# A change to a kernel

A Trainium2 kernel in raw Bass. Each change is traced through the code before it is run; then its result is given, and at the end why.

## The inputs

From the reference program:

~~~python
kernel_name = 'mk_seq_postln_d4_jaxref_r4_6b13e6'
~~~

The reference program's inputs, by name, type and shape:

~~~text
L0_attn_x: float32 [2, 1024, 1024]
L0_attn_Wqk_w: float32 [256, 1024]
L0_attn_Wqk_b: float32 [256]
L0_attn_Wv_w: float32 [128, 1024]
L0_attn_Wv_b: float32 [128]
L0_attn_Wo_w: float32 [1024, 128]
L0_attn_Wo_b: float32 [1024]
L0_ffn_up: float32 [16, 64, 256]
L0_ffn_down: float32 [16, 256, 64]
L0_ffn_perm: int32 [1024]
L1_attn_conv_w: float32 [3, 1024, 768]
L1_attn_conv_b: float32 [768]
L1_attn_wq: float32 [256, 16, 64]
L1_attn_bq: float32 [16, 64]
L1_attn_wk: float32 [256, 16, 64]
L1_attn_bk: float32 [16, 64]
L1_attn_wv: float32 [256, 16, 64]
L1_attn_bv: float32 [16, 64]
L1_attn_wo: float32 [16, 64, 256]
L1_attn_bo: float32 [256]
L1_attn_proj_w: float32 [256, 1024]
L1_attn_proj_b: float32 [1024]
L1_ffn_weight: float32 [1024, 1024]
L1_ffn_bias: float32 [1024]
L1_ffn_gate_w: float32 [8, 1024]
L1_ffn_in_channel_scale: float32 [8, 1024]
L1_ffn_out_channel_scale: float32 [8, 1024]
L2_attn_in_proj_w: float32 [1024, 4096]
L2_attn_conv_w: float32 [2048, 4]
L2_attn_conv_b: float32 [2048]
L2_attn_x_proj_w: float32 [96, 2048]
L2_attn_dt_proj_w: float32 [2048, 64]
L2_attn_dt_bias: float32 [2048]
L2_attn_A_log: float32 [2048, 16]
L2_attn_D_param: float32 [2048]
L2_attn_out_proj_w: float32 [1024, 2048]
L2_attn_dt_ln_w: float32 [64]
L2_attn_B_ln_w: float32 [16]
L2_attn_C_ln_w: float32 [16]
L2_ffn_w_packed: int32 [1024, 512]
L2_ffn_w_scales: float32 [1024, 8]
L2_ffn_perm: int32 [1024]
L2_ffn_bias: float32 [1024]
L3_attn_Wqkv: float32 [1024, 768]
L3_attn_bqkv: float32 [768]
L3_attn_Wo: float32 [256, 1024]
L3_attn_bo: float32 [1024]
L3_ffn_base_W: float32 [1024, 1024]
L3_ffn_base_b: float32 [1024]
L3_ffn_router_W: float32 [15, 1024]
L3_ffn_router_b: float32 [15]
L3_ffn_A: float32 [8, 16, 1024]
L3_ffn_B: float32 [8, 1024, 16]
L3_ffn_expert_map: int32 [15]
~~~

## The kernel

This version passes the check below. Parts that the changes do not touch are left out, as marked.

~~~python
import numpy as np
import concourse.bass as bass
from concourse import mybir
from contextlib import ExitStack
F32 = mybir.dt.float32
F32R = mybir.dt.float32r
I32 = mybir.dt.int32
U32 = mybir.dt.uint32
ACT = mybir.ActivationFunctionType
ALU = mybir.AluOpType
AX = mybir.AxisListType
P = 128
D = 1024
KT = D // P
BATCH, SEQ = 2, 1024
T = BATCH * SEQ
NT = 512
CHUNKS = T // NT
PAD = 1
def cols(X, c, shift=0):
    per = SEQ // NT
    at = PAD + (c % per) * NT + shift
    return X[:, :, c // per, at:at + NT]
class Stage:
# ... lines 25 to 33 left out
    def sb(self, name, shape, dt=F32):
        return self.ctx.enter_context(self.nc.sbuf_tensor(f"{self.name}_{name}", shape, dt))
    def ps(self, name, shape):
        return self.ctx.enter_context(self.nc.psum_tensor(f"{self.name}_{name}", shape, F32))
    def sem(self, name):
        self.sems.append(self.nc.alloc_semaphore(f"{self.name}_{name}"))
        return self.sems[-1]
# ... lines 41 to 46 left out
        self.eng, self.sem, self.n = eng, sem, 0
# ... lines 48 to 53 left out
        self.s, self.K = s, K
# ... lines 55 to 61 left out
        self.summed = s.sem("ln_summed")
# ... lines 63 to 108 left out
        sb = lambda n, s: ctx.enter_context(nc.sbuf_tensor(n, s, F32))
        self.X = sb("state", [P, KT, BATCH, PAD + SEQ + PAD])
# ... lines 111 to 113 left out
        self.ident = sb("ident", [P, P])
# ... lines 115 to 136 left out
    def __init__(self, s, K, acc=ACC):
        self.s, self.K, self.ln, self.ACC = s, K, LayerNorm(s, K), acc
# ... lines 139 to 227 left out
class L0Attn:
    def __init__(self, nc, K, w):
        self.nc, self.K, self.w = nc, K, w
    def project(self, s, o):
        nc, K, w = self.nc, self.K, self.w
# ... lines 233 to 238 left out
        idx_in, b_in = s.sem("idx_in"), s.sem("b_in")
        idx2_ok = s.sem("idx2_ok")
        w_in = [s.sem(f"w_in{k}") for k in range(KT)]
# ... lines 242 to 309 left out
    def attend(self, s, o):
        nc, K, w = self.nc, self.K, self.w
# ... lines 312 to 317 left out
        Kk = s.sb("K", [P, G, SEQ], F32R)
# ... lines 319 to 325 left out
        S = s.ps("S", [P, 2, SEQ])
        st = s.ps("st", [P, 2, NT])
# ... lines 328 to 338 left out
        with nc.Block() as block:
# ... lines 340 to 420 left out
            def _(t):
                t.wait_ge(sel_ok, 2)
                for n, (b, g) in enumerate(steps):
                    for c in range(NST):
                        h = g * G + c // 2
                        at = b * SEQ + (c % 2) * NT
# ... lines 427 to 486 left out
        self.rows = s.sb("rows", [P, KT, GROUPS * P + 1])
# ... lines 488 to 555 left out
        super().__init__(s, K, acc=2)
# ... lines 557 to 614 left out
def unpermute(nc, K, w, scratch):
    with Stage(nc, "unperm") as s:
# ... lines 617 to 620 left out
        back = s.sem("back")
        with nc.Block() as block:
# ... lines 623 to 635 left out
            def _(e):
                e.dma_start(idx[:, :], w["perm"]).then_inc(idx_in, 16)
                rows = scratch.rearrange("(k p b) t -> b p k t", p=P, b=BATCH)
# ... lines 639 to 642 left out
def l0_ffn(nc, K, w):
    with Stage(nc, "l0ffn") as s:
        L0Ffn(s, K, w).run(nc)
    scratch = nc.dram_tensor("l0_state_rows", (D * BATCH, SEQ), F32, kind="Internal").ap()
# ... lines 647 to 652 left out
BHEADS, DH = 16, 64
HW = BHEADS * DH
BLK = 128
UNIT = 256
MASKED = -1.0e9
def conv(nc, K, w, qkv):
    M = 3 * W3 // P
    with Stage(nc, "l1conv") as s:
# ... lines 661 to 663 left out
        w_in = [s.sem(f"w_in{j}") for j in range(2)]
        b_in = s.sem("b_in")
# ... lines 666 to 696 left out
def block_attention(nc, K, w, qkv):
    UNITS = T // UNIT
    HH = 8
    STEPS = UNIT // BLK * (BHEADS // HH)
    place = [(h % 2) * (HH // 2) + h // 2 for h in range(HH)]
    with Stage(nc, "l1att") as s:
# ... lines 703 to 711 left out
        S = s.sb("S", [P, 2, HH, BLK])
# ... lines 713 to 718 left out
        w_in = s.sem("w_in")
# ... lines 720 to 729 left out
        with nc.Block() as block:
# ... lines 731 to 741 left out
            def _(t):
# ... lines 743 to 759 left out
                for u in range(UNITS):
                    at = u * UNIT
# ... lines 762 to 822 left out
            def _(a):
                a.wait_ge(w_in, 16 * 8)
                n_pj = 0
                def evac(dst, width, bias=None):
                    nonlocal n_pj
                    a.wait_ge(pj_ready, n_pj + 1)
                    src = pj[:, n_pj % 3, 0:width]
# ... lines 830 to 861 left out
class L1Proj(DenseLN):
# ... lines 863 to 867 left out
        self.w_in, self.b_in = s.sem("w_in"), s.sem("b_in")
    def sync(self, e):
        e.dma_start(self.W[:, :, :], self.w["proj_w"]).then_inc(self.w_in, 16)
        e.dma_start(self.b[:, :], self.w["proj_b"]).then_inc(self.b_in, 16)
    def v_start(self, v):
        v.wait_ge(self.b_in, 16)
    def t_start(self, t):
        t.wait_ge(self.w_in, 16)
# ... lines 876 to 898 left out
class Router:
    def __init__(self, s, K, E, rT_used, top=None):
        self.s, self.K, self.E, self.top = s, K, E, top
        self.gate = s.sb("gate", [P, KT, E])
# ... lines 903 to 909 left out
        self.ps = s.ps("router", [P, NT])
# ... lines 911 to 944 left out
    def a_exp(self, a, j):
        a.wait_ge(self.shifted, j + 1)
        a.activation(self.p[:, :, :], self.p[:, :, :], ACT.Exp).then_inc(self.exped, 1)
    def v_probs(self, v, j, link):
# ... lines 949 to 953 left out
        if not self.top:
            v.tensor_tensor(self.kept[:, :, :], self.p[:, :, :], r, ALU.mult).then_inc(self.probs, 1)
# ... lines 956 to 997 left out
class L1Ffn(DenseLN):
    E = 8
    def __init__(self, s, K, w):
        super().__init__(s, K, acc=2)
# ... lines 1002 to 1009 left out
        self.w_in = [s.sem(f"w_in{k}") for k in range(KT)]
# ... lines 1011 to 1016 left out
    def sync(self, e):
        e.dma_start(self.r.gate[:, :, :], self.w["gate"]).then_inc(self.r.gate_in, 16)
# ... lines 1019 to 1022 left out
        for k in range(KT):
            e.dma_start(self.W[:, k, :], self.w["weight_T"][k * P:(k + 1) * P, :]).then_inc(self.w_in[k], 16)
    def gpsimd(self, g):
        self.r.g_zero(g, self.chan[:, :, :])
    def a_start(self, a):
        self.r.a_exp(a, 0)
        for k in range(KT):
            a.wait_ge(self.w_in[k], 16)
# ... lines 1031 to 1044 left out
    def v_before(self, v, i):
# ... lines 1046 to 1048 left out
        for m in range(KT):
            v.wait_ge(self.insc, i * KT + m + 1)
            v.tensor_tensor(self.xs[:, m, :], x[:, m, :], self.scaleps[:, 0, :], ALU.mult).then_inc(self.xs_ok, 1)
# ... lines 1052 to 1065 left out
    def a_os(self, a, i, m):
# ... lines 1067 to 1070 left out
        a.activation(self.os[:, n % 2, :], self.scaleps[:, 1, :], ACT.Copy).then_inc(self.os_ok, 1)
# ... lines 1072 to 1099 left out
    return dict(gate=fm(i['L1_ffn_gate_w'].T), bias=i['L1_ffn_bias'].reshape(8,128).T, in_channel=i['L1_ffn_in_channel_scale'],
        out_channel=i['L1_ffn_out_channel_scale'], weight_T=i['L1_ffn_weight'].T)
class L3Ffn(DenseLN):
    N, E, R = 15, 8, 16
    SCALING = 2.0
    def __init__(self, s, K, w):
        super().__init__(s, K, acc=2)
# ... lines 1107 to 1109 left out
        self.A = s.sb("A", [P, KT, P])
# ... lines 1111 to 1118 left out
        self.loraps = s.ps("loraps", [P, 2, NT])
        self.w_in = [s.sem(f"w_in{k}") for k in range(KT)]
# ... lines 1121 to 1128 left out
    def sync(self, e):
        e.dma_start(self.r.gate[:, :, :], self.w["router"]).then_inc(self.r.gate_in, 16)
        e.dma_start(self.r.gate_b[:, :], self.w["router_b"].to_broadcast([P, self.N])).then_inc(self.r.gate_in, 16)
        e.dma_start(self.b[:, :], self.w["base_b"]).then_inc(self.small_in, 16)
        e.dma_start(self.map_i[:, :], self.w["expert_map"]).then_inc(self.small_in, 16)
        e.dma_start(self.A[:, :, :], self.w["A"]).then_inc(self.ab_in, 16)
        e.dma_start(self.B[:, :], self.w["B"]).then_inc(self.ab_in, 16)
        for k in range(KT):
            e.dma_start(self.W[:, k, :], self.w["base_T"][k * P:(k + 1) * P, :]).then_inc(self.w_in[k], 16)
# ... lines 1138 to 1155 left out
    def t_before(self, t, i):
# ... lines 1157 to 1161 left out
        x = cols(self.K.X, i)
        for k in range(KT):
            last = t.matmul(self.loraps[:, 1, :], self.A[:, k, :], x[:, k, :], start=k == 0, stop=k == KT - 1)
        last.then_inc(self.h, 1)
    def a_before(self, a, i):
# ... lines 1167 to 1169 left out
        a.activation(self.w_er[:, :], self.loraps[:, 0, :], ACT.Copy, scale=self.SCALING).then_inc(self.er_ok, 1)
# ... lines 1171 to 1173 left out
    def v_before(self, v, i):
# ... lines 1175 to 1178 left out
        v.tensor_tensor(self.hw[:, i % 2, :], self.loraps[:, 1, :], self.w_er[:, :], ALU.mult).then_inc(self.hw_ok, 1)
    def t_tile(self, t, i, m, acc):
        x = cols(self.K.X, i)
        for k in range(KT):
            if i == m == 0:
                t.wait_ge(self.w_in[k], 16)
# ... lines 1185 to 1188 left out
    def v_tile(self, v, i, m, acc, z, x):
        return v.scalar_tensor_tensor(z, acc, self.b[:, m:m + 1], x, ALU.add, ALU.add)
# ... lines 1191 to 1205 left out
def host_l3ffn(i):
    return dict(router=fm(i['L3_ffn_router_W'].T), router_b=i['L3_ffn_router_b'].reshape(1,15), base_b=i['L3_ffn_base_b'].reshape(8,128).T,
        expert_map=i['L3_ffn_expert_map'].reshape(15,1), A=fm(i['L3_ffn_A'].reshape(128,1024).T), B=i['L3_ffn_B'].transpose(0,2,1).reshape(128,1024),
        base_T=i['L3_ffn_base_W'].T)
DIN = 2048
CT = DIN // P
NS = 16
R = 64
TAP = 4
B_AT, C_AT = 64, 96
NG = 4
GR = NS // NG
def l2_inproj(nc, K, w, xc_dram, ssm_dram):
    with Stage(nc, "l2in") as s:
# ... lines 1220 to 1230 left out
        acc = s.ps("acc", [P, 4, NT])
        ssm = s.ps("ssm", [P, CHUNKS, NT])
        w_in = [s.sem(f"w_in{j}") for j in range(2)]
# ... lines 1234 to 1240 left out
        with nc.Block() as block:
            @block.sync
            def _(e):
                for j in range(2):
                    e.dma_start(W[:, j], w["in_x"][j]).then_inc(w_in[j], 16)
                for dst, name in ((cw, "conv_w"), (cb, "conv_b"), (lnw, "ln_w"), (Wx, "x_proj")):
                    e.dma_start(dst[:], w[name]).then_inc(small_in, 16)
                for ct in range(CT):
                    if ct + 2 < CT:
                        e.wait_ge(acc_ready, CHUNKS * (ct + 1))
                        e.dma_start(W[:, ct % 2], w["in_x"][ct + 2]).then_inc(w_in[ct % 2], 16)
# ... lines 1252 to 1254 left out
                e.dma_start(ssm_dram.rearrange("p (c t) -> p c t", t=NT), sq[:, :, :]).then_inc(ssm_out, 16)
# ... lines 1256 to 1259 left out
            def _(g):
# ... lines 1261 to 1267 left out
                g.memset(meanw[B_AT:B_AT + 32, B_AT:B_AT + NS], 1.0 / NS).then_inc(meanw_ok, 1)
                g.wait_ge(meanw_ok, 3)
                g.memset(meanw[C_AT:C_AT + 32, C_AT:C_AT + NS], 1.0 / NS).then_inc(meanw_ok, 1)
            @block.tensor
            def _(t):
                def project(ct):
                    t.wait_ge(silu_ok, ct + 1)
                    for i in range(CHUNKS):
                        b, h = divmod(i, SEQ // NT)
# ... lines 1277 to 1279 left out
                for ct in range(CT):
                    t.wait_ge(w_in[ct % 2], 16 * (ct // 2 + 1))
                    for i in range(CHUNKS):
# ... lines 1283 to 1285 left out
                        x = cols(K.X, i)
# ... lines 1287 to 1298 left out
            def _(a):
                a.wait_ge(small_in, 64)
                a.wait_ge(pad_ok, 2)
                def silu(ct):
# ... lines 1303 to 1306 left out
                    a.activation(xc[:, ct % 2], cv[:, :, :], ACT.Silu).then_inc(silu_ok, 1)
                for ct in range(CT):
                    for i in range(CHUNKS):
                        n = ct * CHUNKS + i
                        b, h = divmod(i, SEQ // NT)
# ... lines 1312 to 1314 left out
                        at = TAP - 1 + h * NT
                        a.activation(xp[:, ct % 2, b, at:at + NT], acc[:, n % 4, :], ACT.Copy).then_inc(xp_ok, 1)
# ... lines 1317 to 1326 left out
            def _(v):
                link = Chain(v, order).link
                v.wait_ge(small_in, 64)
                for ct in range(CT):
                    v.wait_ge(xp_ok, (ct + 1) * CHUNKS)
                    if ct:
                        v.wait_ge(silu_ok, ct)
                    x = xp[:, ct % 2]
                    link(v.tensor_scalar(cv[:, :, :], x[:, :, 0:SEQ], cw[:, ct, 0:1], cb[:, ct:ct + 1], ALU.mult, ALU.add))
                    for j in range(1, TAP):
                        ins = v.scalar_tensor_tensor(cv[:, :, :], x[:, :, j:j + SEQ], cw[:, ct, j:j + 1], cv[:, :, :], ALU.mult, ALU.add)
                        if j < TAP - 1:
                            link(ins)
                    ins.then_inc(conved, 1)
                v.wait_ge(std_ok, CHUNKS)
                link(v.reciprocal(rs[:, :, :], rs[:, :, :]))
                v.scalar_tensor_tensor(sq[:, :, :], ssm[:, :, :], lnw[:, 0:1], rs[:, :, :], ALU.mult, ALU.mult).then_inc(ssm_ok, 1)
# ... lines 1344 to 1353 stand in the diff
        Wdt = s.sb("Wdt", [P, 2, P])
        A = s.sb("A", [P, CT, NS])
        dtb = s.sb("dtb", [P, CT])
        Dp = s.sb("Dp", [P, CT])
        carry = s.sb("carry", [P, CT, NS])
        ssm = s.sb("ssm", [P, 2, NT])
        xc = s.sb("xc", [P, 3, NT])
        dt = s.sb("dt", [P, 2, NT])
        dtx = s.sb("dtx", [P, NT])
        dtxT = s.sb("dtxT", [P, 2, BLKS, P])
        zs = s.sb("zs", [P, 2, NT])
        u = s.sb("u", [P, NT])
# ... lines 1366 to 1428 stand in the diff
                    if q:
                        e.wait_ge(y_ok, q)
                        p = q - 1
# ... lines 1432 to 1443 stand in the diff
                for j in range(2):
                    e.wait_ge(y_out[j], 16 * ITEMS // 2)
            @block.tensor
# ... lines 1447 to 1472 stand in the diff
                def turn_low(c):
                    t.wait_ge(ssm_in[c % 2], 16 * (c // 2 + 1))
                    if c:
                        t.wait_ge(dtxT_ok, c * CT)
                    for b in range(BLKS):
                        last = t.transpose(tr[:, b, :], ssm[:, c % 2, b * P:(b + 1) * P], K.ident[:, :])
# ... lines 1479 to 1525 stand in the diff
            def _(a):
                a.wait_ge(small_in, 48)
                a.activation(A[:, :, :], A[:, :, :], ACT.Exp).then_inc(a_ok, 1)
                def pre(q):
                    ct = q % CT
                    a.wait_ge(dt_ready, q + 1)
                    if q:
                        a.wait_ge(lr_ok, q)
                        a.wait_ge(c_ok, 2 * q)
                    a.activation(u[:, :], dtp[:, :], ACT.Abs, bias=dtb[:, ct:ct + 1]).then_inc(absd, 1)
                    a.activation(r[:, :], dtp[:, :], ACT.Relu, bias=dtb[:, ct:ct + 1]).then_inc(r_ok, 1)
                    a.wait_ge(absd, q + 1)
                    a.activation(u[:, :], u[:, :], ACT.Exp, scale=-1.0).then_inc(u_ok, 1)
                    a.wait_ge(u_ok, q + 1)
                    a.activation(l[:, :], u[:, :], ACT.Ln, bias=K.one[:, :]).then_inc(l_ok, 1)
                def gate(q):
# ... lines 1542 to 1593 stand in the diff
                    g_.wait_ge(l_ok, q + 1)
                    g_.wait_ge(r_ok, q + 1)
                    if q:
                        g_.wait_ge(dt_ok, q)
                    g_.tensor_tensor(l[:, :], l[:, :], r[:, :], ALU.add).then_inc(lr_ok, 1)
                def dtx_(q):
                    g_.wait_ge(dt_ok, q + 1)
# ... lines 1601 to 1630 stand in the diff
                v.wait_ge(a_ok, 1)
                v.tensor_scalar(A[:, :, :], A[:, :, :], -1.0, None, ALU.mult).then_inc(a_ok, 1)
                def pre_c(q):
                    v.wait_ge(u_ok, q + 1)
                    v.wait_ge(r_ok, q + 1)
                    v.tensor_scalar(dtp[:, :], u[:, :], 1.0, -1.0, ALU.add, ALU.add).then_inc(c_ok, 1)
                    v.wait_ge(c_ok, 2 * q + 1)
                    v.tensor_tensor(dtp[:, :], u[:, :], dtp[:, :], ALU.subtract).then_inc(c_ok, 1)
                def pre_dt(q):
                    if q >= 2:
                        v.wait_ge(dA_ok, (q - 1) * NSG)
                        v.wait_ge(dtx_ok, q - 1)
                    v.wait_ge(lr_ok, q + 1)
                    v.wait_ge(c_ok, 2 * q + 2)
                    v.tensor_tensor(dt[:, q % 2, :], l[:, :], dtp[:, :], ALU.add).then_inc(dt_ok, 1)
                def finish(q):
                    ct = q % CT
                    v.wait_ge(summed, (q + 1) * NSG)
                    link(v.scalar_tensor_tensor(yp[:, :], xc[:, q % 3, :], Dp[:, ct:ct + 1], yp[:, :], ALU.mult, ALU.add))
# ... lines 1650 to 1678 stand in the diff
                        pre_c(q + 1)
                    if g == 3 and q + 1 < ITEMS:
                        pre_dt(q + 1)
                finish(ITEMS - 1)
class L2Out(DenseLN):
    def __init__(self, s, K, w, y_dram):
        super().__init__(s, K)
        self.w, self.y_dram = w, y_dram
        self.W = s.sb("W", [P, 2, CT, P])
        self.y = s.sb("y", [P, 2, CT, NT])
        self.w_in = [s.sem(f"w_in{j}") for j in range(2)]
        self.y_in = [s.sem(f"y_in{j}") for j in range(2)]
    def sync(self, e):
        def load_y(i):
            e.dma_start(self.y[:, i % 2], self.y_dram[:, :, i * NT:(i + 1) * NT].rearrange("k p t -> p k t")).then_inc(self.y_in[i % 2], 16)
        def load_w(n):
            e.dma_start(self.W[:, n % 2], self.w["out_w"][n % KT]).then_inc(self.w_in[n % 2], 16)
# ... lines 1696 to 1705 left out
    def t_tile(self, t, i, m, acc):
        n = i * KT + m
        t.wait_ge(self.w_in[n % 2], 16 * (n // 2 + 1))
# ... lines 1709 to 1713 left out
    def v_tile(self, v, i, m, acc, z, x):
        return v.tensor_tensor(z, acc, x, ALU.add)
def l2_attn(nc, K, w):
    xc_dram = nc.dram_tensor("l2_xc", (CT, P, T), F32, kind="Internal").ap()
    ssm_dram = nc.dram_tensor("l2_ssm", (P, T), F32, kind="Internal").ap()
    y_dram = nc.dram_tensor("l2_y", (CT, P, T), F32, kind="Internal").ap()
    l2_inproj(nc, K, w, xc_dram, ssm_dram)
    l2_scan(nc, K, w, xc_dram, ssm_dram, y_dram)
    with Stage(nc, "l2out") as s:
        L2Out(s, K, w, y_dram).run(nc)
def host_l2attn(i):
# ... lines 1725 to 1727 left out
    xpw[:, :R] = x[:, :R]; xpw[:, B_AT:B_AT + NS] = x[:, R:R + NS]; xpw[:, C_AT:C_AT + NS] = x[:, R + NS:]
    lnw = np.zeros((P, 1), np.float32)
    lnw[:R, 0] = i['L2_attn_dt_ln_w']; lnw[B_AT:B_AT + NS, 0] = i['L2_attn_B_ln_w']; lnw[C_AT:C_AT + NS, 0] = i['L2_attn_C_ln_w']
    dtp = np.zeros((P, DIN), np.float32)
    dtp[:R] = i['L2_attn_dt_proj_w'].T
    tile = lambda a: a.reshape(KT, P, CT, P).transpose(2, 1, 0, 3)
    chan = lambda a: a.reshape(CT, P, -1).transpose(1, 0, 2)
    return dict(in_x=tile(wi[:, :DIN]), in_z=tile(wi[:, DIN:]), conv_w=chan(i['L2_attn_conv_w']), conv_b=chan(i['L2_attn_conv_b'])[..., 0],
        ln_w=lnw, x_proj=chan(xpw), dt_proj=dtp, A_log=chan(i['L2_attn_A_log']), dt_bias=chan(i['L2_attn_dt_bias'])[..., 0],
        D=chan(i['L2_attn_D_param'])[..., 0], out_w=i['L2_attn_out_proj_w'].T.reshape(CT, P, KT, P).transpose(2, 1, 0, 3))
GS = 128
def unpack_l2_weights(nc, w_packed_T, w_scales_T, perm2, scratch):
    HT = D // 2 // P
    with Stage(nc, "unpack") as s:
        packed = s.sb("packed", [P, 2, D], I32)
        scale = s.sb("scale", [P, 2, D])
# ... lines 1744 to 1751 left out
        with nc.Block() as block:
            @block.sync
            def _(e):
                e.dma_start(idx[:, :, :], perm2).then_inc(idx_in, 16)
                for t in range(HT):
# ... lines 1757 to 1759 left out
                    for h in range(2):
                        g = 2 * t + h
                        e.dma_start(scale[64 * h:64 * h + 64, t % 2, :],
                                    w_scales_T[g:g + 1, :].to_broadcast([64, D])).then_inc(loaded[t % 2], 16)
            @block.vector
            def _(v):
                for t in range(HT):
                    v.wait_ge(loaded[t % 2], 48 * (t // 2 + 1))
                    for h in range(2):
# ... lines 1769 to 1776 left out
                        v.scalar_tensor_tensor(w[:, h, :], nib[:, h, :], -8.0, scale[:, t % 2, :], ALU.add, ALU.mult).then_inc(made, 1)
# ... lines 1778 to 1787 left out
class L2Ffn(DenseLN):
    def __init__(self, s, K, w_rows, bias):
# ... lines 1790 to 1793 left out
        self.w_in = [s.sem(f"w_in{k}") for k in range(KT)]
        self.b_in = s.sem("b_in")
    def sync(self, e):
        e.dma_start(self.b[:, :], self.bias).then_inc(self.b_in, 16)
        for k in range(KT):
            e.dma_start(self.W[:, k, :], self.w_rows[k * P:(k + 1) * P, :]).then_inc(self.w_in[k], 16)
    def v_start(self, v):
        v.wait_ge(self.b_in, 16)
    def t_tile(self, t, i, m, acc):
        x = cols(self.K.X, i)
        for k in range(KT):
            if i == m == 0:
                t.wait_ge(self.w_in[k], 16)
            last = t.matmul(acc, self.W[:, k, m * P:(m + 1) * P], x[:, k, :], start=k == 0, stop=k == KT - 1)
        return last
    def v_tile(self, v, i, m, acc, z, x):
        return v.scalar_tensor_tensor(z, acc, self.b[:, m:m + 1], x, ALU.add, ALU.add)
def l2_ffn(nc, K, w):
    scratch = nc.dram_tensor("l2_rows", (D, D), F32, kind="Internal").ap()
# ... lines 1813 to 1821 left out
def l3_project(nc, K, w, qk, vt):
    with Stage(nc, "l3proj") as s:
        W = s.sb("W", [P, KT, 3 * DA])
        b = s.sb("b", [P, 2 * DK])
        acc = s.ps("acc", [P, 4, NT])
        vacc = s.ps("vacc", [P, 2, NT])
        w_in = [s.sem(f"w_in{k}") for k in range(KT)]
        b_in = s.sem("b_in")
        acc_ready, acc_ok, v_ready, v_ok = (s.sem(x) for x in ("acc_ready", "acc_ok", "v_ready", "v_ok"))
        M = 2 * DK
        with nc.Block() as block:
            @block.sync
            def _(e):
                e.dma_start(b[:, :], w["bqk"]).then_inc(b_in, 16)
                for k in range(KT):
                    e.dma_start(W[:, k, :], w["wqkv"][k * P:(k + 1) * P, :]).then_inc(w_in[k], 16)
            @block.tensor
            def _(t):
                for i in range(CHUNKS):
                    x = cols(K.X, i)
                    for m in range(M):
# ... lines 1843 to 1845 left out
                        for k in range(KT):
                            if n == 0:
                                t.wait_ge(w_in[k], 16)
# ... lines 1849 to 1858 left out
            def _(a):
                a.wait_ge(b_in, 16)
# ... lines 1861 to 1870 left out
def l3_attend(nc, K, w, qk, vt, oT):
    with Stage(nc, "l3att") as s:
# ... lines 1873 to 1876 left out
        S = s.ps("S", [P, 2, NT])
        tp = s.ps("tp", [P, QTS, P])
        op = s.ps("op", [P, 2, NT])
# ... lines 1880 to 1885 left out
        with nc.Block() as block:
# ... lines 1887 to 1919 left out
            def _(v):
                link = Chain(v, order).link
                v.wait_ge(bv_in, 16)
                for n in range(N):
# ... lines 1924 to 1928 left out
                    v.tensor_scalar(r[:, 1:2], r[:, 0:1], SC, None, ALU.mult).then_inc(nm, 1)
                    v.wait_ge(exped, n + 1)
                    link(v.reciprocal(r[:, 3:4], r[:, 2:3]))
                    v.tensor_scalar(E[:, n % 2, :], E[:, n % 2, :], r[:, 3:4], None, ALU.mult).then_inc(e_ok, 1)
# ... lines 1933 to 1942 left out
            def _(a):
                def exp(n):
# ... lines 1945 to 1948 left out
                    a.activation(E[:, n % 2, :], S[:, :, :], ACT.Exp, scale=SC, bias=r[:, 1:2], accum_out=r[:, 2:3]).then_inc(exped, 1)
                exp(0)
                for n in range(N):
# ... lines 1952 to 1956 left out
                    a.activation(PT[:, n % 2], tp[:, :, :], ACT.Copy).then_inc(pt_ok, 1)
class L3Out(DenseLN):
    def __init__(self, s, K, w, o):
# ... lines 1960 to 1963 left out
        self.w_in, self.b_in = s.sem("w_in"), s.sem("b_in")
    def sync(self, e):
        e.dma_start(self.W[:, :, :], self.w["wo"]).then_inc(self.w_in, 16)
        e.dma_start(self.b[:, :], self.w["bo"]).then_inc(self.b_in, 16)
    def v_start(self, v):
        v.wait_ge(self.b_in, 16)
    def t_start(self, t):
        t.wait_ge(self.w_in, 16)
# ... lines 1972 to 1992 left out
def store_state(nc, K, out):
    with nc.Block() as block:
        @block.sync
        def _(e):
            rows = out.rearrange("(k p) (b t) -> b p k t", p=P, b=BATCH)
            for b in range(BATCH):
                e.dma_start(rows[b], K.X[:, :, b, PAD:PAD + SEQ]).then_inc(K.out_stored, 16)
# ... lines 2000 to 2003 left out
        K = Consts(nc, ctx)
# ... lines 2005 to 2042 left out
~~~

## The check

Each version is built for the chip and then run in the instruction-level simulator with its race detector on. The run must end, and the outputs must be finite and agree with the reference within bounds. A version can fail by a data race, a semaphore race, a deadlock, NaN or inf, wrong values, a read of memory that it has not written, or a refusal by the build. The simulator fills memory that was never written with NaN and refuses most reads of bytes that still belong to an earlier tile.

## Change 1, to the kernel above

~~~diff
--- before.py
+++ after.py
@@ -1344,10 +1344,17 @@
 SGR = 2
 NSG = NS // SGR
 BLKS = NT // P
+KINDS = "YXYXYXWW"
+Z_POS = 4
 def l2_scan(nc, K, w, xc_dram, ssm_dram, y_dram):
     SLOTS = 7
+    BANKS = 3
+    TURNS = NSG + 1
+    XG = [g for g in range(NSG) if KINDS[g] == "X"]
+    BG = [g for g in range(NSG) if KINDS[g] != "X"]
     with Stage(nc, "l2scan") as s:
-        DB = s.sb("DB", [P, NSG, BLKS, P, SGR])
+        DB = s.sb("DB", [P, len(XG), BLKS, P, SGR])
+        Bb = s.sb("Bb", [P, len(BG), SGR, NT])
         Cb = s.sb("Cb", [P, NS, NT])
         BT = s.sb("BT", [P, BLKS, NS])
         Wz = s.sb("Wz", [P, 2, KT, P])
@@ -1366,63 +1373,104 @@
         l = s.sb("l", [P, NT])
         r = s.sb("r", [P, NT])
         h = s.sb("h", [P, SLOTS, SGR, NT])
-        dBx = s.ps("dBx", [P, 2, NT * SGR])
+        ring = s.ps("ring", [P, BANKS, SGR * NT])
         yp = s.ps("yp", [P, NT])
-        zp = s.ps("zp", [P, NT])
         dtp = s.ps("dtp", [P, NT])
-        tr = s.ps("tr", [P, BLKS, P])
+        tr = dtp[:, :].rearrange("p (b c) -> p b c", b=BLKS)
         small_in = s.sem("small_in")
         a_ok = s.sem("a_ok")
-        w_in = [s.sem(f"w_in{j}") for j in range(2)]
+        wz_in = [s.sem(f"wz_in{j}") for j in range(2)]
+        wdt_in = [s.sem(f"wdt_in{j}") for j in range(2)]
         xc_in = [s.sem(f"xc_in{j}") for j in range(3)]
         ssm_in = [s.sem(f"ssm_in{j}") for j in range(2)]
         c_in = [s.sem(f"c_in{g}") for g in range(NSG)]
+        b_in = [s.sem(f"b_in{g}") for g in BG]
         dt_ready, z_ready = s.sem("dt_ready"), s.sem("z_ready")
         absd, u_ok, l_ok, r_ok = (s.sem(x) for x in ("absd", "u_ok", "l_ok", "r_ok"))
         c_ok, lr_ok, dt_ok, dtx_ok, z_ok = (s.sem(x) for x in ("c_ok", "lr_ok", "dt_ok", "dtx_ok", "z_ok"))
         turned, dtxT_ok = s.sem("turned"), s.sem("dtxT_ok")
         bt_ready, bt_ok = s.sem("bt_ready"), s.sem("bt_ok")
-        db_ok = [s.sem(f"db_ok{g}") for g in range(NSG)]
-        dA_ok, dBx_ok, h_ok, carried, hC_ok, summed = (s.sem(x) for x in ("dA_ok", "dBx_ok", "h_ok", "carried", "hC_ok", "summed"))
+        db_ok = [s.sem(f"db_ok{j}") for j in range(len(XG))]
+        dA_ok, h_ok, summed = s.sem("dA_ok"), s.sem("h_ok"), s.sem("summed")
+        dBx_t, dBx_g = s.sem("dBx_t"), s.sem("dBx_g")
+        hC_v, hC_g = s.sem("hC_v"), s.sem("hC_g")
+        carried_v, carried_g = s.sem("carried_v"), s.sem("carried_g")
         y_ok = s.sem("y_ok")
         y_out = [s.sem(f"y_out{j}") for j in range(2)]
         order = s.sem("order")
         ITEMS = CHUNKS * CT
         STEPS = ITEMS * NSG
         HALVES = SEQ // NT
+        kind = lambda st: KINDS[st % NSG]
         first = lambda q: (q // CT) % HALVES == 0
-        carries = lambda st: min(st, 0) + sum(min(max(st - c * CT * NSG, 0), CT * NSG) for c in range(0, CHUNKS, HALVES))
-        db_inc = lambda g: SGR * BLKS if g % 2 == 0 else 1
-        db_need = lambda c, g: 1 + c * db_inc(g)
+        def upto(kinds, st):
+            q, g = divmod(st + 1, NSG)
+            return q * sum(k in kinds for k in KINDS) + sum(k in kinds for k in KINDS[:g])
+        def carries(kinds, st):
+            q, g = divmod(st + 1, NSG)
+            whole = sum(first(i) for i in range(q))
+            return whole * sum(k in kinds for k in KINDS) + (sum(k in kinds for k in KINDS[:g]) if g and first(q) else 0)
+        def turn_of(st):
+            q, g = divmod(st, NSG)
+            return q * TURNS + g + (g >= Z_POS)
+        def wait_banks(e, turn):
+            if turn < BANKS:
+                return
+            q, at = divmod(turn - BANKS, TURNS)
+            if at == Z_POS:
+                e.wait_ge(z_ok, q + 1)
+                return
+            st = q * NSG + at - (at > Z_POS)
+            if kind(st) == "Y":
+                e.wait_ge(hC_v, upto("Y", st))
+            else:
+                e.wait_ge(h_ok, st + 1)
+        def wait_hC(e, st):
+            if kind(st) == "Y":
+                e.wait_ge(hC_v, upto("Y", st))
+            else:
+                e.wait_ge(hC_g, upto("XW", st))
         with nc.Block() as block:
             @block.sync
             def _(e):
-                def weights(q):
+                def z_weights(q):
+                    if q >= 2:
+                        e.wait_ge(z_ready, q - 1)
+                    e.dma_start(Wz[:, q % 2], w["in_z"][q % CT]).then_inc(wz_in[q % 2], 16)
+                def dt_weights(q):
                     ct = q % CT
                     if q >= 2:
-                        e.wait_ge(z_ready, q - 1)
                         e.wait_ge(dt_ready, q - 1)
-                    e.dma_start(Wz[:, q % 2], w["in_z"][ct]).then_inc(w_in[q % 2], 16)
-                    e.dma_start(Wdt[:, q % 2, :], w["dt_proj"][:, ct * P:(ct + 1) * P]).then_inc(w_in[q % 2], 16)
+                    e.dma_start(Wdt[:, q % 2, :], w["dt_proj"][:, ct * P:(ct + 1) * P]).then_inc(wdt_in[q % 2], 16)
                 def channels(q):
                     c, ct = divmod(q, CT)
                     e.dma_start(xc[:, q % 3, :], xc_dram[ct][:, c * NT:(c + 1) * NT]).then_inc(xc_in[q % 3], 16)
                 def low_rank(c):
                     e.dma_start(ssm[:, c % 2, :], ssm_dram[:, c * NT:(c + 1) * NT]).then_inc(ssm_in[c % 2], 16)
+                def rows(dst, at, c, sem):
+                    src = ssm_dram[at:at + SGR, c * NT:(c + 1) * NT]
+                    e.dma_start(dst, src[None, :, :].to_broadcast([P, SGR, NT])).then_inc(sem, 16)
+                def rows_b(c, g):
+                    if c:
+                        e.wait_ge(dBx_g, upto("YW", (c * CT - 1) * NSG + g))
+                    rows(Bb[:, BG.index(g)], B_AT + g * SGR, c, b_in[BG.index(g)])
                 def rows_c(c, g):
                     if c:
-                        e.wait_ge(hC_ok, (c * CT - 1) * NSG + g + 1)
-                    src = ssm_dram[C_AT + g * SGR:C_AT + (g + 1) * SGR, c * NT:(c + 1) * NT]
-                    e.dma_start(Cb[:, g * SGR:(g + 1) * SGR, :], src[None, :, :].to_broadcast([P, SGR, NT])).then_inc(c_in[g], 16)
+                        wait_hC(e, (c * CT - 1) * NSG + g)
+                    rows(Cb[:, g * SGR:(g + 1) * SGR, :], C_AT + g * SGR, c, c_in[g])
                 low_rank(0)
                 for dst, name in ((A, "A_log"), (dtb, "dt_bias"), (Dp, "D")):
                     e.dma_start(dst[:], w[name]).then_inc(small_in, 16)
-                weights(0)
+                dt_weights(0)
                 channels(0)
+                dt_weights(1)
                 channels(1)
-                weights(1)
                 for g in range(NSG):
+                    if g in BG:
+                        rows_b(0, g)
                     rows_c(0, g)
+                z_weights(0)
+                z_weights(1)
                 low_rank(1)
                 for q in range(ITEMS):
                     c, ct = divmod(q, CT)
@@ -1432,12 +1480,18 @@
                         e.dma_start(y_dram[p % CT][:, p // CT * NT:(p // CT + 1) * NT], zs[:, p % 2, :]).then_inc(y_out[p % 2], 16)
                     if q + 2 < ITEMS:
                         channels(q + 2)
-                        weights(q + 2)
+                        dt_weights(q + 2)
                     if ct == 1 and c and c + 1 < CHUNKS:
                         low_rank(c + 1)
                     if ct == CT - 1 and c + 1 < CHUNKS:
                         for g in range(NSG):
+                            if g in BG:
+                                rows_b(c + 1, g)
                             rows_c(c + 1, g)
+                            if g == NSG // 2 and q + 2 < ITEMS:
+                                z_weights(q + 2)
+                    elif q + 2 < ITEMS:
+                        z_weights(q + 2)
                 e.wait_ge(y_ok, ITEMS)
                 p = ITEMS - 1
                 e.dma_start(y_dram[p % CT][:, p // CT * NT:(p // CT + 1) * NT], zs[:, p % 2, :]).then_inc(y_out[p % 2], 16)
@@ -1447,26 +1501,28 @@
             def _(t):
                 def dt_tile(q):
                     c, ct = divmod(q, CT)
-                    t.wait_ge(w_in[q % 2], 32 * (q // 2 + 1))
+                    t.wait_ge(wdt_in[q % 2], 16 * (q // 2 + 1))
                     if ct == 0:
                         t.wait_ge(ssm_in[c % 2], 16 * (c // 2 + 1))
                     if q:
-                        t.wait_ge(dt_ok, q)
+                        t.wait_ge(dtxT_ok, q)
+                    t.wait_ge(bt_ok, (q - 1) // CT + 1 if q else 1)
+                    if q and ct == 0:
+                        t.wait_ge(bt_ok, c + 1)
                     t.matmul(dtp[:, :], Wdt[:, q % 2, :], ssm[:, c % 2, :], start=True, stop=True).then_inc(dt_ready, 1)
                 def z_part(q, k0, k1):
-                    c = q // CT
-                    if k0 == 0 and q:
-                        t.wait_ge(z_ok, q)
-                    x = cols(K.X, c)
+                    turn = q * TURNS + Z_POS
+                    if k0 == 0:
+                        t.wait_ge(wz_in[q % 2], 16 * (q // 2 + 1))
+                        wait_banks(t, turn)
+                    x = cols(K.X, q // CT)
                     for k in range(k0, k1):
-                        last = t.matmul(zp[:, :], Wz[:, q % 2, k, :], x[:, k, :], start=k == 0, stop=k == KT - 1)
+                        last = t.matmul(ring[:, turn % BANKS, 0:NT], Wz[:, q % 2, k, :], x[:, k, :], start=k == 0, stop=k == KT - 1)
                     if k1 == KT:
                         last.then_inc(z_ready, 1)
                 def turn(q):
                     t.wait_ge(dtx_ok, q + 1)
-                    if q:
-                        t.wait_ge(dtxT_ok, q)
-                    t.wait_ge(bt_ok, q // CT + 1)
+                    t.wait_ge(dt_ok, q + 1)
                     for b in range(BLKS):
                         last = t.transpose(tr[:, b, :], dtx[:, b * P:(b + 1) * P], K.ident[:, :])
                     last.then_inc(turned, 1)
@@ -1479,47 +1535,46 @@
                     last.then_inc(bt_ready, 1)
                 def make_dBx(st):
                     q, g = divmod(st, NSG)
-                    if g == 0:
+                    at = turn_of(st)
+                    if g == XG[0]:
                         t.wait_ge(dtxT_ok, q + 1)
                     if q % CT == 0:
-                        t.wait_ge(db_ok[g], db_need(q // CT, g))
-                    if st >= 2:
-                        t.wait_ge(h_ok, st - 1)
+                        c = q // CT
+                        t.wait_ge(db_ok[XG.index(g)], 1 + c * SGR * BLKS)
+                    wait_banks(t, at)
                     for b in range(BLKS):
-                        last = t.matmul(dBx[:, st % 2, b * P * SGR:(b + 1) * P * SGR], dtxT[:, q % 2, b, :],
-                                        DB[:, g, b].rearrange("p t n -> p (t n)"), start=True, stop=True)
-                    last.then_inc(dBx_ok, 1)
+                        last = t.matmul(ring[:, at % BANKS, b * P * SGR:(b + 1) * P * SGR], dtxT[:, q % 2, b, :],
+                                        DB[:, XG.index(g), b].rearrange("p t n -> p (t n)"), start=True, stop=True)
+                    last.then_inc(dBx_t, 1)
                 def total(st):
                     q, g = divmod(st, NSG)
-                    t.wait_ge(hC_ok, st + 1)
+                    wait_hC(t, st)
                     if g == 0 and q:
                         t.wait_ge(y_ok, q)
                     for j in range(SGR):
                         last = t.matmul(yp[:, :], K.ident[:, :], h[:, st % SLOTS, j, :], start=g == 0 and j == 0, stop=g == NSG - 1 and j == SGR - 1)
                     last.then_inc(summed, 1)
+                turn_low(0)
                 dt_tile(0)
-                turn_low(0)
-                z_part(0, 0, KT)
                 turn(0)
-                make_dBx(0)
                 make_dBx(1)
                 dt_tile(1)
                 for st in range(STEPS):
                     q, g = divmod(st, NSG)
-                    if st + 2 < STEPS:
+                    if st + 2 < STEPS and kind(st + 2) == "X":
                         make_dBx(st + 2)
-                    if q + 1 < ITEMS and 1 <= g <= 6:
-                        k0 = g - 1 if g <= 5 else 6
-                        k1 = k0 + 1 if g <= 4 else k0 + (1 if g == 5 else 2)
-                        z_part(q + 1, (0, 1, 2, 3, 4, 6)[g - 1], (1, 2, 3, 4, 6, 8)[g - 1])
+                    if g == 2:
+                        z_part(q, 0, 4)
+                    if g == 4:
+                        z_part(q, 4, KT)
                     if st >= 2:
                         total(st - 2)
                     if g == 5 and q + 1 < ITEMS:
                         turn(q + 1)
-                    if g == 6 and q + 2 < ITEMS:
-                        dt_tile(q + 2)
                     if g == 7 and q % CT == CT - 2 and q // CT + 1 < CHUNKS:
                         turn_low(q // CT + 1)
+                    if g == 7 and q + 2 < ITEMS:
+                        dt_tile(q + 2)
                 total(STEPS - 2)
                 total(STEPS - 1)
             @block.scalar
@@ -1542,52 +1597,55 @@
                     a.wait_ge(z_ready, q + 1)
                     if q >= 2:
                         a.wait_ge(y_out[q % 2], 16 * (q // 2))
-                    a.activation(zs[:, q % 2, :], zp[:, :], ACT.Silu).then_inc(z_ok, 1)
+                    a.activation(zs[:, q % 2, :], ring[:, (q * TURNS + Z_POS) % BANKS, 0:NT], ACT.Silu).then_inc(z_ok, 1)
                 def take_dtxT(q):
                     a.wait_ge(turned, q + 1)
                     if q >= 2:
-                        a.wait_ge(dBx_ok, (q - 1) * NSG)
-                    a.activation(dtxT[:, q % 2], tr[:, :, :], ACT.Copy).then_inc(dtxT_ok, 1)
+                        a.wait_ge(dBx_t, (q - 1) * len(XG))
+                    a.activation(dtxT[:, q % 2], tr, ACT.Copy).then_inc(dtxT_ok, 1)
                 def take_low(c):
                     a.wait_ge(bt_ready, c + 1)
                     if c:
-                        for g in range(NSG):
-                            a.wait_ge(db_ok[g], db_need(c - 1, g))
+                        for j in range(len(XG)):
+                            a.wait_ge(db_ok[j], 1 + (c - 1) * SGR * BLKS)
                     a.activation(BT[:, :, :], tr[:, :, B_AT:B_AT + NS], ACT.Copy).then_inc(bt_ok, 1)
                 def diag(c, g):
                     a.wait_ge(bt_ok, c + 1)
-                    a.wait_ge(dBx_ok, (c * CT - 1) * NSG + g + 1)
+                    a.wait_ge(dBx_t, upto("X", (c * CT - 1) * NSG + g))
                     for b in range(BLKS):
                         for j in range(SGR):
                             n = g * SGR + j
-                            a.activation(DB[:, g, b, :, j], K.ident[:, :], ACT.Copy, scale=BT[:, b, n:n + 1]).then_inc(db_ok[g], 1)
+                            a.activation(DB[:, XG.index(g), b, :, j], K.ident[:, :], ACT.Copy, scale=BT[:, b, n:n + 1]).then_inc(db_ok[XG.index(g)], 1)
+                take_low(0)
                 pre(0)
-                take_low(0)
                 a.wait_ge(a_ok, 2)
                 take_dtxT(0)
                 for st in range(STEPS):
                     q, g = divmod(st, NSG)
-                    ct = q % CT
+                    c, ct = divmod(q, CT)
+                    at = turn_of(st)
                     if g == 0:
                         a.wait_ge(dt_ok, q + 1)
-                    if st >= SLOTS:
-                        a.wait_ge(summed, st - SLOTS + 1)
+                    if kind(st) == "X":
+                        if st >= SLOTS:
+                            a.wait_ge(summed, st - SLOTS + 1)
+                    else:
+                        wait_banks(a, at)
                     for j in range(SGR):
                         n = g * SGR + j
-                        last = a.activation(h[:, st % SLOTS, j, :], dt[:, q % 2, :], ACT.Exp, scale=A[:, ct, n:n + 1])
+                        dst = h[:, st % SLOTS, j, :] if kind(st) == "X" else ring[:, at % BANKS, j * NT:(j + 1) * NT]
+                        last = a.activation(dst, dt[:, q % 2, :], ACT.Exp, scale=A[:, ct, n:n + 1])
                     last.then_inc(dA_ok, 1)
-                    if g == 0:
-                        gate(q)
                     if g == 1 and q + 1 < ITEMS:
                         pre(q + 1)
+                    if g == 5:
+                        gate(q)
                     if g == 7 and q + 1 < ITEMS:
                         take_dtxT(q + 1)
-                    if g == 0 and ct == CT - 1 and q // CT + 1 < CHUNKS:
-                        take_low(q // CT + 1)
-                    if st >= 2:
-                        back, at = divmod(st - 2, NSG)
-                        if back % CT == CT - 1 and back // CT + 1 < CHUNKS and at % 2 == 0:
-                            diag(back // CT + 1, at)
+                    if g == 7 and ct == CT - 2 and c + 1 < CHUNKS:
+                        take_low(c + 1)
+                    if ct == CT - 1 and c + 1 < CHUNKS and g and kind(st - 1) == "X":
+                        diag(c + 1, g - 1)
             @block.gpsimd
             def _(g_):
                 def low(q):
@@ -1601,30 +1659,39 @@
                     g_.wait_ge(xc_in[q % 3], 16 * (q // 3 + 1))
                     if q:
                         g_.wait_ge(turned, q)
+                        g_.wait_ge(dBx_g, q * len(BG))
                     g_.tensor_tensor(dtx[:, :], dt[:, q % 2, :], xc[:, q % 3, :], ALU.mult).then_inc(dtx_ok, 1)
-                def diag(c, g):
-                    g_.wait_ge(bt_ok, c + 1)
-                    g_.wait_ge(dBx_ok, (c * CT - 1) * NSG + g + 1)
-                    g_.tensor_tensor(DB[:, g], K.ident[:, None, :, None].to_broadcast([P, BLKS, P, SGR]),
-                                     BT[:, :, None, g * SGR:(g + 1) * SGR].to_broadcast([P, BLKS, P, SGR]), ALU.mult).then_inc(db_ok[g], 1)
+                def make_dBx(st):
+                    q, g = divmod(st, NSG)
+                    if q % CT == 0:
+                        g_.wait_ge(b_in[BG.index(g)], 16 * (q // CT + 1))
+                    if g == 0:
+                        g_.wait_ge(dtx_ok, q + 1)
+                    if st >= SLOTS:
+                        g_.wait_ge(summed, st - SLOTS + 1)
+                    g_.tensor_tensor(h[:, st % SLOTS], dtx[:, None, :].to_broadcast([P, SGR, NT]), Bb[:, BG.index(g)], ALU.mult).then_inc(dBx_g, 1)
                 low(0)
                 dtx_(0)
+                make_dBx(0)
+                make_dBx(2)
                 for st in range(STEPS):
                     q, g = divmod(st, NSG)
-                    c = q // CT
+                    c, ct = divmod(q, CT)
+                    if st + 3 < STEPS and kind(st + 3) != "X":
+                        make_dBx(st + 3)
                     if q + 1 < ITEMS and g == 2:
                         low(q + 1)
                     if q + 1 < ITEMS and g == 4:
                         dtx_(q + 1)
-                    if q % CT == 0:
+                    if kind(st) == "Y":
+                        continue
+                    if ct == 0:
                         g_.wait_ge(c_in[g], 16 * (c + 1))
                     g_.wait_ge(h_ok, st + 1)
+                    hs = h[:, st % SLOTS]
                     if first(q):
-                        g_.wait_ge(carried, carries(st + 1))
-                    hs = h[:, st % SLOTS]
-                    g_.tensor_tensor(hs, hs, Cb[:, g * SGR:(g + 1) * SGR, :], ALU.mult).then_inc(hC_ok, 1)
-                    if q % CT == CT - 1 and c + 1 < CHUNKS and g % 2 == 1:
-                        diag(c + 1, g)
+                        g_.tensor_copy(carry[:, ct, g * SGR:(g + 1) * SGR], hs[:, :, NT - 1]).then_inc(carried_g, 1)
+                    g_.tensor_tensor(hs, hs, Cb[:, g * SGR:(g + 1) * SGR, :], ALU.mult).then_inc(hC_g, 1)
             @block.vector
             def _(v):
                 link = Chain(v, order).link
@@ -1650,29 +1717,43 @@
                     z = zs[:, q % 2, :]
                     v.wait_ge(z_ok, q + 1)
                     v.tensor_tensor(z, z, yp[:, :], ALU.mult).then_inc(y_ok, 1)
+                v.wait_ge(bt_ok, 1)
+                for j, g in enumerate(XG):
+                    v.tensor_tensor(DB[:, j], K.ident[:, None, :, None].to_broadcast([P, BLKS, P, SGR]),
+                                    BT[:, :, None, g * SGR:(g + 1) * SGR].to_broadcast([P, BLKS, P, SGR]), ALU.mult).then_inc(db_ok[j], 1)
                 pre_c(0)
                 pre_dt(0)
-                v.wait_ge(bt_ok, 1)
-                for g in range(NSG):
-                    v.tensor_tensor(DB[:, g], K.ident[:, None, :, None].to_broadcast([P, BLKS, P, SGR]),
-                                    BT[:, :, None, g * SGR:(g + 1) * SGR].to_broadcast([P, BLKS, P, SGR]), ALU.mult).then_inc(db_ok[g], 1)
                 for st in range(STEPS):
                     q, g = divmod(st, NSG)
                     c, ct = divmod(q, CT)
+                    pairs = ring[:, turn_of(st) % BANKS, :]
+                    hs = h[:, st % SLOTS]
                     v.wait_ge(dA_ok, st + 1)
-                    v.wait_ge(dBx_ok, st + 1)
+                    if kind(st) == "X":
+                        v.wait_ge(dBx_t, upto("X", st))
+                        dA, dBx = hs, pairs.rearrange("p (t n) -> p n t", n=SGR)
+                        out = hs
+                    else:
+                        v.wait_ge(dBx_g, upto("YW", st))
+                        dA, dBx = pairs.rearrange("p (n t) -> p n t", n=SGR), hs
+                        out = dA if kind(st) == "Y" else hs
                     if not first(q):
-                        v.wait_ge(carried, carries(st - CT * NSG + 1))
-                    x = dBx[:, st % 2, :].rearrange("p (t n) -> p n t", n=SGR)
+                        if kind(st) == "Y":
+                            v.wait_ge(carried_v, carries("Y", st - CT * NSG))
+                        else:
+                            v.wait_ge(carried_g, carries("XW", st - CT * NSG))
                     for j in range(SGR):
                         n = g * SGR + j
                         init = 0.0 if first(q) else carry[:, ct, n:n + 1]
-                        hs = h[:, st % SLOTS, j, :]
-                        last = v.tensor_tensor_scan(hs, hs, x[:, j, :], init, ALU.mult, ALU.add)
+                        last = v.tensor_tensor_scan(out[:, j, :], dA[:, j, :], dBx[:, j, :], init, ALU.mult, ALU.add)
                     last.then_inc(h_ok, 1)
-                    if first(q):
+                    if kind(st) == "Y":
                         v.wait_ge(h_ok, st + 1)
-                        v.tensor_copy(carry[:, ct, g * SGR:(g + 1) * SGR], h[:, st % SLOTS, :, NT - 1]).then_inc(carried, 1)
+                        if first(q):
+                            v.tensor_copy(carry[:, ct, g * SGR:(g + 1) * SGR], out[:, :, NT - 1]).then_inc(carried_v, 1)
+                        if ct == 0:
+                            v.wait_ge(c_in[g], 16 * (c + 1))
+                        v.tensor_tensor(hs, out, Cb[:, g * SGR:(g + 1) * SGR, :], ALU.mult).then_inc(hC_v, 1)
                     if g == 2 and q:
                         finish(q - 1)
                     if g == 2 and q + 1 < ITEMS:
~~~

### Trace

1. Hunks in order.
- Constants: `KINDS = "YXYXYXWW"`, so `XG` = [1,3,5] and `BG` = [0,2,4,6,7]. `DB` shrinks and `Bb` is new.
- PSUM: `dBx`, `zp` and `tr` go. `ring` [P,3,1024] comes, and `tr` becomes a view of `dtp`.
- Semaphores: `w_in` splits into `wz_in`/`wdt_in`. `b_in`, `dBx_t/g`, `hC_v/g` and `carried_v/g` are new.
- Helpers: `upto`, `carries`, `turn_of`, `wait_banks`, `wait_hC`.
- Sync: B rows are loaded by broadcast and weights are split.
- Tensor: z goes into `ring`, dBx only for X, and `dt_tile` moves to g=7.
- Scalar: exp goes to `h` (X) or `ring` (Y, W). `gate` moves to g=5 and `take_low` to ct=CT-2, g=7.
- GpSimd: makes dBx for Y and W, copies `carry` for X and W, multiplies X and W by C.
- Vector: per-kind scan operands; Y also does its own carry and C product.

2. Space. `DB` was 8·4·128·2·4 = 32768 bytes per partition. It is now 12288, and `Bb` is 5·2·512·4 = 20480. The sum is unchanged. PSUM is `ring` 12 KiB (6 banks) + `yp` 1 + `dtp` 1 = 8 banks, which fits exactly.

3. Operands. GpSimd touches `h`, `dtx`, `Bb`, `Cb` and `carry`, all SBUF. The scan for X takes `hs` and PSUM pairs; for Y and W, PSUM pairs and `hs`. The Y product takes PSUM `out` and SBUF `Cb`. Each has one PSUM tensor input, and PSUM writes are fp32. Each exp fills 512 columns (one bank), and each dBx matmul 256 columns inside one bank. The layouts agree: X is read as (t n), and ACT's j·NT blocks as (n t).

4. Ring turns. In item q, g0..3 take turns 0..3, z takes 4, g4..7 take 5..8. Waits: turn 3 on g0 (`hC_v`), 4 on g1 (`h_ok`), 5 on g2 (`hC_v`), 6 on g3, 7 on z (`z_ok`), 8 on g4 (`hC_v`). The next item's 0 waits on g5, 1 on g6, 2 on g7. Does z cover the slot's second bank, which it never writes? `z_part` itself waited for `h_ok` of g1, and `z_ok` follows it, so turn 7 is ordered after both. Between z's two parts PE writes only g5's slot (turn 6) and `yp`, so no start flag clears z's bits.

5. Counts. `upto("YW", 7)`: divmod(8,8) = (1,0), giving 5. GpSimd's order is 0, 2, then 4 (st=1), 6 (3), 7 (4), 8 (5), 10 (7): ascending, so the count names the right step. PE's X order is 1, 3 (st=1), 5 (3), 9 (7): also ascending. `carries("Y", 0)` at q=16 is 1. At q=48, g=0 it is 16·3+1 = 49, matching chunk 2's first copy. The last `upto("XW", 511)` is 64·5 = 320, the final `hC_g`.

6. Does sharing `dtp` with `tr` let one use overwrite another? Start: `turn_low(0)`, ACT `take_low(0)` gives bt_ok=1, and `dt_tile(0)` waits for it. ACT reads `dtp`; V rewrites it after `u_ok` and `r_ok`; `pre_dt` reads it. `turn(0)` waits `dt_ok` 1, and `dt_tile(1)` waits `dtxT_ok` 1. Middle, q=14: PE g=7 `turn_low(1)` waits `dtxT_ok` 16, which ACT gives at q=14, g=7 just before `take_low(1)`. Then `dt_tile(16)` waits `bt_ok` 2. Every use is bracketed, and the removed `dt_ok` wait is implied by `dtxT_ok`.

7. Deadlock round the item boundary. PE at (q-1,7) wants `make_dBx(q,1)`: `take_dtxT(q)` and `h_ok` of (q-1,6). ACT at g7 needs `hC_v` of g4 and `turned`, which PE gave at g5. V at g6 needs exp(6), which needs `z_ok` from ACT's `gate` at g5, fed by PE's z at g4. GpSimd made dBx(6) at its g3, needing `summed` of the previous g7, which PE gives at (q-1,1). The low-rank chain runs ACT `pre` g1, V `pre_c` g2, GpSimd `low` g2, V `pre_dt` g3, GpSimd `dtx_` g4, PE `turn` g5. No edge goes back. GpSimd's `continue` stands below `low` and `dtx_`, so neither is skipped.

8. Sync at a chunk edge, q=15. `rows_b(1,g)` and `rows_c(1,g)` wait for item 15's uses in g order. GpSimd at (15,5) needs `b_in` for g0, whose load waited for dBx(15,0). At (15,7) it needs g2, behind `hC_g` of (15,1), already done. At (16,3) it needs g6, behind `z_ready` 16 and hC up to (15,5). `z_weights(17)` is issued at g=4 in that loop, ahead of its use at (17,2). This drains.

9. `h` slots. GpSimd's write for Y/W and ACT's for X both wait `summed` ≥ st-6, the total of st-7. `make_dBx(7)` waits 1, given at PE st=2. V's Y product overwrites `hs` after its own `h_ok` wait. `dtx` is overwritten only after `turned` q and `dBx_g` 5q: at st=4 five have been issued, so the wait can be met.

10. DB rebuild. V gives `db_ok[j]`=1. `take_low(1)` waits for that before overwriting `BT`. `diag(1,1)` at (15,2) waits `dBx_t` for (15,1) and adds 8. PE wants 9. V's increment precedes ACT's, so no wait has two possible suppliers.

11. Carry. For X/W, GpSimd does `g_.tensor_copy(carry..., hs[:, :, NT - 1])` and then overwrites `hs` with no wait between. Is the read ordered before the write? The Trainium skill's GPSIMD page keeps each core on its own 16 partitions, starting N+1 after finishing its share of N. Both instructions use the same partitions, so each core reads before it writes. PE follows `hC_g`, behind the copy. On Vector, the Y copy reads `out` before the product whose `hC_v` frees the bank, in FIFO order. A detector demanding a self-wait for such a pair would object; the printed lines do not show one that does.

12. Values. GpSimd forms dt·x·B from DRAM rows 64+2g+j, the same rows that `BT` takes by transposing. C rows are 96+2g+j as before. Carry is copied before the C multiplication in both kinds. The arithmetic is the same recurrence.

13. Weighing. No fault was followed to a failure. The riskiest new access is the shared `ring`, closed by `wait_banks` with `e.wait_ge(hC_v, upto("Y", st))` and `h_ok`. Next is the GpSimd copy before the in-place multiply, closed by per-core order. The remaining doubt is a race report there. A pass is the forecast.

Verdict before the run: it passes the check (chance of passing: 75 in 100).

### Result

The version failed with a data race.

~~~text
RaceCondition: Single-core race (core 0)
WRITE(l2scan_h) without proper synchronization with prior op READ(l2scan_h) which is Pool instruction #88, but this WRITE is only synchronized with Pool instructions through #85.
Prior Instruction I-17323 :  PL TensorCopy wait:S[l2scan_h_ok]>=2 out=[dt.float32@l2scan_carry_set+2:[[256, 128], [1, 2]]] in=[dt.float32@l2scan_h_set+1535:[[7168, 128], [512, 2]]]  update:S[l2scan_carried_g]++1
Current Instruction I-17324 :  PL TensorTensor out=[dt.float32@l2scan_h_set+1024:[[7168, 128], [1, 1024]]] in=[dt.float32@l2scan_h_set+1024:[[7168, 128], [1, 1024]], dt.float32@l2scan_Cb_set+1024:[[8192, 128], [1, 1024]]] op=AluOpType.mult  update:S[l2scan_hC_g]++1
~~~

## Trying a fix

The message sets the prior read, Pool instruction #88 (`TensorCopy` I-17323), against the next write, `TensorTensor` I-17324, which is synchronized only through #85. This is st=1 of item 0. The copy reads `h` elements 1535 and 2047. The multiply rewrites 1024 to 2047 in place and waits on nothing after the copy. Step 11 placed the pair but cleared it by per-core order, which the check does not accept. The change moved the copy to GpSimd and dropped the old wait on `carried`. The repair tried here orders the multiply after the copy's own increment, with a count that includes this step. Waiting inside `if first(q)` does that only where a copy exists. Vector's Y product writes `hs`, not the copied `out`, so it lacks this slip.

~~~diff
--- before.py
+++ after.py
@@ -1692,4 +1692,5 @@
                     if first(q):
                         g_.tensor_copy(carry[:, ct, g * SGR:(g + 1) * SGR], hs[:, :, NT - 1]).then_inc(carried_g, 1)
+                        g_.wait_ge(carried_g, carries("XW", st))
                     g_.tensor_tensor(hs, hs, Cb[:, g * SGR:(g + 1) * SGR, :], ALU.mult).then_inc(hC_g, 1)
             @block.vector
~~~

`carries("XW", st)` is 1 at st=1 and 81 at st=257, exactly the copies issued by then, so the multiply follows its own copy and the wait can always be met. It depends on GpSimd alone, so it closes no cycle and takes no space. The risk is a second race hidden behind this early one, in `ring` or `dtp`. Their waits recount cleanly, so a pass is likely. Chance of passing: 85 in 100.

The patched version passed the check.

The run confirms that the missing order was between GpSimd's `carry` copy and its in-place multiply; no second fault showed in the check, and the patched version was not run on a chip. The patch cures the reported race with a real semaphore wait. It gives up the multiply's freedom to start on one core before the copy has completed on all of them, in the `first(q)` items. The rest of the change stays, and no other printed place needs the same mend.

## Why change 1 failed

The rule comes from the message: for this check, queue order on Pool does not order a write after an earlier read of the same bytes. Before the change, Vector copied `carry`, and Pool's `g_.wait_ge(carried, carries(st + 1))` held the multiply back.

For the chip, the Trainium skill's GPSIMD page has each core begin instruction N+1 after finishing its share of N. Both operands cover the same 128 partitions, so by that page only the checker objects.

The trace in hindsight. Step 11 went wrong. It found the exact pair and closed it with "each core reads before it writes", an argument about the chip, while the check includes a race detector. It then said that "the printed lines do not show" a detector demanding such a wait.

The printed code pointed the other way. Scalar waits `a.wait_ge(u_ok, q + 1)` on its own Exp before Ln. Vector waits `v.wait_ge(c_ok, 2 * q + 1)` on its own increment, and the Y branch waits `v.wait_ge(h_ok, st + 1)` after its own scan. Those show that queue order was not relied on.

Closer still, the diff removes the wait on `carried` that stood before the same in-place multiply, and no step listed it among the removed waits. Step 13 repeated the error by ranking the pair as closed, though it did name the right place for the remaining doubt. The counts in steps 2, 4, 5 and 9 hold on recount.

To carry over. When a change moves a read onto the engine that next overwrites those bytes and drops the semaphore wait that separated them, check, between the read and the overwrite, for an explicit drain or for a wait on the read's own increment or on one that is given only after the read has completed. Per-core order on Pool may protect the chip, but this race detector does not accept it.
